# A change to a kernel

A Trainium2 kernel in raw Bass. Each change is traced through the code before it is run; then its result is given, and at the end why.

## The inputs

From the reference program:

~~~python
kernel_name = 'mk_xattn_ffn_d1_seqx_r8_371e19'
~~~

The reference program's inputs, by name, type and shape:

~~~text
x: float32 [32, 64, 128]
ctx_1024: float32 [32, 64, 128]
L0_xattn_Wq: float32 [128, 128]
L0_xattn_bq: float32 [128]
L0_xattn_Wk: float32 [128, 128]
L0_xattn_bk: float32 [128]
L0_xattn_Wv: float32 [128, 128]
L0_xattn_bv: float32 [128]
L0_ffn_gate_w: float32 [128, 8]
L0_ffn_gate_b: float32 [8]
L0_ffn_w1: float32 [8, 128, 1024]
L0_ffn_b1: float32 [8, 1024]
L0_ffn_w2: float32 [8, 512, 128]
L0_ffn_b2: float32 [8, 128]
~~~

## The kernel

This version passes the check below. Parts that the changes do not touch are left out, as marked.

~~~python
from contextlib import ExitStack
import numpy as np
import concourse.bass as bass
from concourse import mybir
F32 = mybir.dt.float32
F32R = mybir.dt.float32r
BF16 = mybir.dt.bfloat16
I32 = mybir.dt.int32
ALU = mybir.AluOpType
ACT = mybir.ActivationFunctionType
AX = mybir.AxisListType.X
P = 128
BATCH, SEQ, D = 32, 64, 128
TOK = BATCH * SEQ
NT = TOK // P
G = NT // 2
SLOTS = SEQ // 2
E = 8
FF = 512
FC = FF // P
CH = 2
XT = 256
MAX_TILES = (CH * TOK - E) // XT + E
HALVES = XT // P
AHEAD = 3
NCOL = HALVES * (MAX_TILES + AHEAD)
HOT_STARTS = (0, NT // 2, NT, CH * NT - NT // 2, CH * NT - NT // 4)
HOT_PARTS = tuple(zip(HOT_STARTS, HOT_STARTS[1:] + (CH * NT,)))
QUAD = D // 4
NEG = -3.0e38
LN_EPS = 1e-5
LOGISTIC_R, LOGISTIC_N = 3.9, 10
_W = [("ident", 128), ("fwd", 2 * 128), ("alt", 2 * 2), ("wave", 1), ("dc", 128), ("pick", 3),
      ("inv", 2 * 3 * 128), ("tri", 128), ("ones", 128), ("iota", 128), ("pcol", 1), ("choice", CH * NT),
      ("rev", E), ("steps", E), ("reset", E * NT), ("dummy", NCOL)]
COL, _at = {}, 0
# ... lines 37 to 39 left out
NCONST = _at
NFIRST = COL["inv"][0]
FROM_RE = {(0, 0, 0): (0, 1), (0, 0, 1): (2, 1), (1, 0, 0): (2, -1), (1, 0, 1): (0, 1),
           (0, 1, 0): (1, 1), (0, 1, 1): (3, 1), (1, 1, 0): (3, 1), (1, 1, 1): (1, -1)}
FROM_IM = {(0, 0, 0): (1, -1), (0, 0, 1): (3, -1), (1, 0, 0): (3, -1), (1, 0, 1): (1, 1),
           (0, 1, 0): (0, 1), (0, 1, 1): (2, 1), (1, 1, 0): (2, -1), (1, 1, 1): (0, 1)}
def constants():
# ... lines 47 to 51 left out
    def put(name, v):
        c[:, COL[name][0]:COL[name][1]] = np.asarray(v, np.float64).reshape(P, -1)
    s, k = np.arange(SEQ), np.arange(SLOTS)
    ang = 2 * np.pi * np.outer(s, k) / SEQ
    fwd = np.zeros((P, 2, 2, SLOTS))
# ... lines 57 to 60 left out
    alt = np.zeros((P, 2))
# ... lines 62 to 78 left out
    wave = np.sin(alpha * lam) * np.cos(-2.0 * lam + beta * lam ** 2)
    put("wave", np.tile(1.0 + 0.1 * wave, 2))
# ... lines 81 to 83 left out
    put("iota", np.tile(np.arange(P), (P, 1)))
    put("pcol", np.arange(P))
    put("choice", np.tile(1 + np.arange(CH * NT), (P, 1)))
    put("rev", np.tile(E - np.arange(E), (P, 1)))
    put("steps", np.tile(XT * np.arange(E), (P, 1)))
    reset = np.ones((P, E, NT))
    reset[:, :, 0] = 0
    put("reset", reset)
    put("dummy", P + CH * TOK + P * np.arange(NCOL)[None, :] + np.arange(P)[:, None])
    put("dc", np.tile(SEQ * (np.arange(P) % SLOTS == 0), (P, 1)))
    put("pick", np.eye(P)[:, :3])
    nyq = np.zeros((BATCH, NT, P))
    for b in range(BATCH):
        nyq[b, b // 2, (b % 2) * SEQ:(b % 2 + 1) * SEQ] = (-1.0) ** s * cubed[SLOTS].real / SEQ
    return c.astype(np.float32), nyq.reshape(BATCH, -1).astype(np.float32), float(mem_scale)
class Steps:
    def __init__(self, eng, sem):
        self.eng, self.sem, self.n, self.base = eng, sem, 0, 0
    def done(self, ins):
        ins.then_inc(self.sem, 1)
        self.n += 1
    def settle(self):
        self.eng.wait_ge(self.sem, self.base + self.n)
    def enter(self, at, per_body):
        self.start, self.per_body = self.n, per_body
        self.base, self.n = self.start + at * per_body, 0
    def leave(self, times):
        assert self.n == self.per_body, (self.n, self.per_body)
        self.base, self.n = 0, self.start + times * self.per_body
def build(nc, x, ctx_in, wq, bq, wk, bk, wv, bv, gate_w, gate_b, w1, b1, w2, b2, cst, nyq, out, mem_scale):
    xn_dram = nc.dram_tensor("xn_rows", [TOK, D], F32, kind="Internal").ap()
    y_rows = CH * TOK + P * NCOL
    y_dram = nc.dram_tensor("y_rows", [y_rows, D], F32, kind="Internal").ap()
    tiles = lambda ap: ap.rearrange("(t p) d -> p t d", p=P)
    x_t, ctx_t, out_t, xn_t = tiles(x), tiles(ctx_in), tiles(out), tiles(xn_dram)
    with ExitStack() as ctx:
        def sb(name, shape, dt=F32):
            return ctx.enter_context(nc.sbuf_tensor(name, shape, dt))
        def sem(name):
            return ctx.enter_context(nc.semaphore(name))
        const = sb("const", [P, NCONST])
        shared_a = sb("shared_a", [P, NT * P])
        nyq_inv = shared_a
# ... lines 127 to 129 left out
        x1_sb = sb("x1_sb", [P, NT, D])
        w_raw = sb("w_raw", [P, 3, D])
        basis = sb("basis", [P, 3, 2, 2 * D])
        bias3 = sb("bias3", [3, 3, D])
        shared_b = sb("shared_b", [P, CH * NT * NCOL])
        bsplit = shared_b[0:3, 0:4 * 3 * D].rearrange("p (n d) -> p n d", n=4)
        bhalf = sb("bhalf", [3, 3, 3 * D], BF16)
        bbasis = sb("bbasis", [P, 3, 2 * D], BF16)
        dc3 = sb("dc3", [P, P], BF16)
        gw_sb = sb("gw_sb", [P, E])
        gb_sb = sb("gb_sb", [P, 1, E])
        w1_hi = sb("w1_hi", [P, E, 2 * FF], F32R)
        w1_lo = sb("w1_lo", [P, E, 2 * FF], F32R)
        w1_spare = sb("w1_spare", [P, 2, 2 * FF])
        w2_sb = sb("w2_sb", [P, E * FC, D])
        w1_raw = [x1_sb[:].rearrange("p (e t) d -> p e (t d)", e=2), w1_spare[:],
                  w2_sb[:].rearrange("p (e n) d -> p e (n d)", e=4)]
        b1_rows = sb("b1_rows", [E * 2 * FC, P])
        b2_sb = sb("b2_sb", [P, E, D])
        b1_col = sb("b1_col", [P, E * 2 * FC])
        stats = sb("stats", [P, NT, 6])
        tok = sb("tok", [P, 16, NT])
# ... lines 152 to 165 left out
        sums_n = sb("sums_n", [P, 2, 64])
# ... lines 167 to 176 left out
        tri_b = sb("tri_b", [P, P], BF16)
        ones_b = sb("ones_b", [P, P], BF16)
# ... lines 179 to 182 left out
        iota_b = sb("iota_b", [P, P], BF16)
        choice_b = sb("choice_b", [P, CH * NT], BF16)
# ... lines 185 to 199 left out
        bank = ctx.enter_context(nc.psum_tensor("bank", [P, 8, 512], F32))
        def C(name, rows=P):
            return const[0:rows, COL[name][0]:COL[name][1]]
        def sums_from(m2, s):
            n0 = m2[:, 0].rearrange("p q (c d) -> p q c d", d=QUAD)
            n1 = m2[:, 1].rearrange("p q (c d) -> p q c d", d=QUAD)
            add = s.rearrange("p (q r d) -> p q r d", q=2, d=QUAD)[:, :, 0:5:4]
            sub = s[:, 3 * QUAD:9 * QUAD].rearrange("p (q r d) -> p q r d", q=2, d=QUAD)[:, :, 0:3:2]
            return (add, n0[:, :, ::-1], n1), (sub, n0[:, ::-1, ::-1], n1[:, ::-1])
        const_in, rest_in, ctx_in_s, w_in, small_in = (sem(n) for n in ("const_in", "rest_in", "ctx_in", "w_in", "small_in"))
        x_in = [sem(f"x_in{c}") for c in range(2)]
        bias_in, b1_in, w1_hi_ready, w1_ready = (sem(n) for n in ("bias_in", "b1_in", "w1_hi_ready", "w1_ready"))
        w1_in = [sem(f"w1_in{i}") for i in range(3)]
        w2_in, nyq_in, padded = sem("w2_in"), sem("nyq_in"), sem("padded")
        w_turned, basis_ready, parts_ready, bias_ready, b1_turned, b1_ready = (
            sem(n) for n in ("w_turned", "basis_ready", "parts_ready", "bias_ready", "b1_turned", "b1_ready"))
# ... lines 216 to 221 left out
        dft_done, spec_ready, proj_done, prod1_ready, half1_ready, prod2_ready, half2_ready, sums_ready, att_done, x1_ready = (
            sem(n) for n in ("dft_done", "spec_ready", "proj_done", "prod1_ready", "half1_ready", "prod2_ready",
                             "half2_ready", "sums_ready", "att_done", "x1_ready"))
# ... lines 225 to 239 left out
        def _(sp):
            for c in range(2):
                sp.dma_start(x_sb[:, 8 * c:8 * c + 8, :], x_t[:, 8 * c:8 * c + 8, :]).then_inc(x_in[c], 16)
            sp.dma_start(ctx_sb[:], ctx_t).then_inc(ctx_in_s, 16)
            sp.dma_start(const[:, NFIRST:], cst[:, NFIRST:]).then_inc(rest_in, 16)
            sp.wait_ge(padded, 4)
            sp.dma_start(nyq_inv[0:BATCH, :], nyq).then_inc(nyq_in, 16)
            sp.wait_ge(small_in, 48)
            for i, (first, end) in enumerate(((0, 2), (2, 4), (4, E))):
                sp.dma_start(w1_raw[i], w1[first:end].rearrange("e d h -> d e h")).then_inc(w1_in[i], 16)
            for c in range(4):
                sp.wait_ge(xn_ready, 4 * (c + 1))
                sp.dma_start(xn_t[:, 4 * c:4 * c + 4, :], q_sb[:, 4 * c:4 * c + 4, :]).then_inc(xn_out, 16)
            sp.wait_ge(w1_ready, E)
            sp.dma_start(w2_sb[:], w2.rearrange("e (c f) d -> f (e c) d", f=P)).then_inc(w2_in, 16)
            sp.wait_ge(bounds_ready, 1)
            last = sp.value_load(bounds[0:1, E - 1:E], min_val=E, max_val=MAX_TILES)
            for h in range(HALVES):
                sp.wait_ge(scattered[0][h], ((last + 1) // 2) * 16 + 16)
                sp.wait_ge(scattered[1][h], (last // 2) * 16 + 32)
            sp.wait_ge(xn_out, 64)
            y_back = y_dram[0:CH * TOK].rearrange("(c t p) d -> p c t d", p=P, c=CH)
            for c in range(4):
                for j in range(CH):
                    sp.dma_start(y_in[:, j, 4 * c:4 * c + 4, :], y_back[:, j, 4 * c:4 * c + 4, :]).then_inc(y_in_s[c], 16)
            for c in range(4):
                sp.wait_ge(res_ready, c + 1)
                sp.dma_start(out_t[:, 4 * c:4 * c + 4, :], res[:, 4 * c:4 * c + 4, :]).then_inc(out_done, 16)
            sp.wait_ge(out_done, 64)
        @block.scalar
        def _(a):
            a.dma_start(const[:, 0:NFIRST], cst[:, 0:NFIRST]).then_inc(const_in, 16)
            for i, b in enumerate((bq, bk, bv)):
                a.dma_start(bias3[:, i, :], b.partition_broadcast(3)).then_inc(bias_in, 16)
            for i, w in enumerate((wq, wk, wv)):
                a.dma_start(w_raw[:, i, :], w).then_inc(w_in, 16)
            a.dma_start(b1_rows[:], b1.rearrange("e (c f) -> (e c) f", f=P)).then_inc(b1_in, 16)
            a.dma_start(b2_sb[:].rearrange("p e d -> p (e d)"),
                        b2.rearrange("e d -> (e d)").partition_broadcast(P)).then_inc(small_in, 16)
            a.dma_start(gw_sb[:], gate_w).then_inc(small_in, 16)
            a.dma_start(gb_sb[:, 0, :], gate_b.partition_broadcast(P)).then_inc(small_in, 16)
            a.wait_ge(var_ready, 1)
            nc.scalar.activation(tok[:, 3, :], tok[:, 2, :], ACT.Sqrt).then_inc(sd_ready, 1)
            nc.scalar.activation(tok[:, 6, :], tok[:, 1, :], ACT.Sqrt, scale=float(D)).then_inc(sd_ready, 1)
            nc.scalar.activation(taken_a[:], tok[0:1, 2, 0:1], ACT.Exp)
            a.wait_ge(norm_ready, 1)
# ... lines 286 to 288 left out
            def to_basis(m, table):
                for (r, ri, c), (part, sign) in table.items():
                    at = r * 128 + ri * 64 + c * QUAD
                    nc.scalar.activation(basis[:, :, m, at:at + QUAD], turned[:, :, part * QUAD:(part + 1) * QUAD],
                                         ACT.Copy, scale=float(sign)).then_inc(basis_ready, 1)
            to_basis(0, FROM_RE)
            to_basis(1, FROM_IM)
            def high_parts(i):
                a.wait_ge(w1_in[i], 16)
                for j in range(2):
                    nc.scalar.activation(w1_hi[:, 2 * i + j, :], w1_raw[i][:, j, :], ACT.Copy).then_inc(w1_hi_ready, 1)
            high_parts(0)
            a.wait_ge(scale_ready, 1)
            def normalise(tiles):
                for t in tiles:
                    nc.scalar.activation(q_sb[:, t, :], x_sb[:, t, :], ACT.Identity,
                                         bias=tok[:, 10, t:t + 1], scale=tok[:, 9, t:t + 1]).then_inc(q_ready, 1)
            def keep_spectra(g, par):
                a.wait_ge(dft_done, g + 1)
                nc.scalar.activation(spec[:, par].rearrange("p s r n -> p (s r n)"), bank[:, par, :],
                                     ACT.Copy).then_inc(spec_ready, 1)
            def keep_q(g, par):
                a.wait_ge(proj_done, g + 1)
                nc.scalar.activation(q_basis[:, par, :], bank[:, 2 + par, 0:256], ACT.Copy).then_inc(q_basis_ready, 1)
            normalise(range(0, 4))
            keep_spectra(0, 0)
            normalise(range(4, 8))
            keep_spectra(1, 1)
            keep_q(0, 0)
            normalise(range(8, 12))
            keep_q(1, 1)
            normalise(range(12, NT))
            keep_spectra(2, 0)
            a.wait_ge(nyq_dft, 1)
            nc.scalar.activation(spec_n[:], bank[:, 7, 0:2 * BATCH], ACT.Copy).then_inc(nyq_spec, 1)
            a.wait_ge(nyq_proj, 1)
            nc.scalar.activation(q_n[:], bank[0:BATCH, 6, 0:128], ACT.Copy).then_inc(nyq_q, 1)
            high_parts(1)
            a.wait_ge(w1_in[2], 16)
            with a.Fori(1, G // 2 - 1) as i:
                for par in range(2):
                    keep_q(2 * i + par, par)
                    keep_spectra(2 * i + par + 1, 1 - par)
                    nc.scalar.activation(w1_hi[:, bass.ds(2 * i + par + 2, 1), :], w1_raw[2][:, bass.ds(2 * i + par - 2, 1), :],
                                         ACT.Copy).then_inc(w1_hi_ready, 1)
            keep_q(G - 2, 0)
            keep_spectra(G - 1, 1)
            keep_q(G - 1, 1)
            def keep_xnT(b):
                a.wait_ge(xn_turned, b + 1)
                nc.scalar.activation(xnT[:, 4 * b:4 * b + 4, :].rearrange("p t n -> p (t n)"), bank[:, b, :],
                                     ACT.Copy).then_inc(xnT_first, 1)
# ... lines 341 to 359 left out
            def keep_xT_hi(n):
                a.wait_ge(xT_turned, n + 1)
                nc.scalar.activation(xT_hi[:], bank[:, 4, 0:XT], ACT.Copy).then_inc(xT_hi_ready, 1)
# ... lines 363 to 380 left out
        def _(v):
            st = Steps(v, v_step)
            def op(fn, *args, **kw):
                if st.n:
                    st.settle()
                st.done(fn(*args, **kw))
            tt, ts, stt, cp = nc.vector.tensor_tensor, nc.vector.tensor_scalar, nc.vector.scalar_tensor_tensor, nc.vector.tensor_copy
            def ln_moments(part):
                me, mo, ve, vo = (stats[:, part, j] for j in (1, 4, 2, 5))
                st.done(tt(tok[:, 0, part], me, mo, ALU.add))
                st.done(tt(tok[:, 1, part], me, mo, ALU.subtract))
                st.done(tt(tok[:, 2, part], ve, vo, ALU.add))
                st.settle()
                st.done(ts(tok[:, 0, part], tok[:, 0, part], 0.5, None, ALU.mult))
                st.done(tt(tok[:, 1, part], tok[:, 1, part], tok[:, 1, part], ALU.mult))
                op(stt, tok[:, 1, part], tok[:, 1, part], D / 4.0, tok[:, 2, part], ALU.mult, ALU.add)
                st.settle()
                st.done(ts(tok[:, 2, part], tok[:, 1, part], 1.0 / D, LN_EPS, ALU.mult, ALU.add))
                return ts(tok[:, 1, part], tok[:, 1, part], 1.0 / D, None, ALU.mult)
            def ln_rstd(part):
                st.done(nc.vector.reciprocal(tok[:, 4, part], tok[:, 3, part]))
                op(tt, tok[:, 5, part], tok[:, 4, part], tok[:, 4, part], ALU.mult)
                op(tt, tok[:, 5, part], tok[:, 5, part], tok[:, 2, part], ALU.mult)
                op(ts, tok[:, 5, part], tok[:, 5, part], -0.5, 1.5, ALU.mult, ALU.add)
                op(tt, tok[:, 4, part], tok[:, 4, part], tok[:, 5, part], ALU.mult)
            every = slice(0, NT)
            for pad in (dc3[:], bbasis[:].rearrange("p s d -> p (s d)"), nyq_inv[:],
                        sums_n[:].rearrange("p q n -> p (q n)")):
                nc.vector.memset(pad, 0.0).then_inc(padded, 1)
            v.wait_ge(padded, 4)
            for c in range(2):
                v.wait_ge(x_in[c], 16)
                for t in range(8 * c, 8 * c + 8):
                    st.done(nc.vector.bn_stats(stats[:, t, :], x_sb[:, t, :]))
            st.settle()
            ln_moments(every).then_inc(var_ready, 1)
            v.wait_ge(var_ready, 1)
            v.wait_ge(sd_ready, 2)
            ln_rstd(every)
            st.settle()
            tt(tok[:, 5, :], tok[:, 4, :], tok[:, 6, :], ALU.mult).then_inc(norm_ready, 1)
            v.wait_ge(exp_ready, 1)
            op(ts, tok[:, 8, :], tok[:, 7, :], 1.0, None, ALU.add)
            op(nc.vector.reciprocal, tok[:, 8, :], tok[:, 8, :])
            for _ in range(LOGISTIC_N):
                op(ts, tok[:, 7, :], tok[:, 8, :], -1.0, 1.0, ALU.mult, ALU.add)
                op(stt, tok[:, 8, :], tok[:, 8, :], LOGISTIC_R, tok[:, 7, :], ALU.mult, ALU.mult)
            op(ts, tok[:, 8, :], tok[:, 8, :], 0.1, 0.95, ALU.mult, ALU.add)
            v.wait_ge(const_in, 16)
            op(stt, tok[:, 9, :], tok[:, 8, :], C("wave"), tok[:, 4, :], ALU.mult, ALU.mult)
            st.settle()
            stt(tok[:, 10, :], tok[:, 9, :], -1.0, tok[:, 0, :], ALU.mult, ALU.mult).then_inc(scale_ready, 1)
            st.done(cp(dc3[0:3, :], C("dc", 3)))
            v.wait_ge(parts_ready, 1)
            parts = bsplit[:, 2, :].rearrange("p (s d) -> p s d", s=3)
            for (r, ri, c), (part, sign) in FROM_RE.items():
                at = r * 128 + ri * 64 + c * QUAD
                ts(bbasis[0:3, :, at:at + QUAD], parts[:, :, part * QUAD:(part + 1) * QUAD], float(sign), None,
                   ALU.mult).then_inc(bias_ready, 1)
            v.wait_ge(b1_turned, 1)
            cp(b1_col[:], bank[:, 5, 0:E * 2 * FC]).then_inc(b1_ready, 1)
            v.wait_ge(rest_in, 16)
            st.done(cp(tri_b[:], C("tri")))
            st.done(cp(ones_b[:], C("ones")))
            st.done(cp(iota_b[:], C("iota")))
            st.done(cp(choice_b[:], C("choice")))
            def multiply(left, right, prod, rows=P):
                n = prod.shape[1]
                for j in range(2):
                    l = left[:, :, j * QUAD:(j + 1) * QUAD].unsqueeze(2).to_broadcast([rows, n, 4, QUAD])
                    r = right[:, 128 * j:128 * j + 128].rearrange("p (m c) -> p m c", c=QUAD).unsqueeze(
                        1).to_broadcast([rows, n, 4, QUAD])
                    o = prod[:, :, 128 * j:128 * j + 128].rearrange("p n (m c) -> p n m c", c=QUAD)
                    last = tt(o, l, r, ALU.mult)
                return last
            def combine(half, dst):
                h = half[:].rearrange("p (i q) n -> p i q n", i=2)
                st.done(tt(dst[:, :, 0, :], h[:, :, 0, 0:64], h[:, :, 1, 64:128], ALU.subtract))
                st.done(tt(dst[:, :, 1, :], h[:, :, 0, 64:128], h[:, :, 1, 0:64], ALU.add))
            def residual(g, par):
                v.wait_ge(att_done, g + 1)
                pair = bass.ds(2 * g, 2)
                tt(x1_sb[:, pair, :], x_sb[:, pair, :], bank[:, 6 + par, 0:256].rearrange("p (t d) -> p t d", t=2),
                   ALU.add).then_inc(x1_ready, 1)
            def residual_stats(g):
                v.wait_ge(x1_ready, g + 1)
                for j in range(2):
                    st.done(nc.vector.bn_stats(stats[:, bass.ds(2 * g + j, 1), :], x1_sb[:, bass.ds(2 * g + j, 1), :]))
            def finish(g, par):
                v.wait_ge(half2_ready, g + 1)
                combine(half2, mat2)
            def finish_sums(g, par):
                (o, n0, n1), (o2, m0, m1) = sums_from(mat2, sums[:, par])
                tt(o, n0, n1, ALU.add)
                tt(o2, m0, m1, ALU.subtract).then_inc(sums_ready, 1)
            def stage(g, par, residuals, has_before=True, beside=None):
                qk = bank[:, 2 + par, :].rearrange("p (s n) -> p s n", s=2)
                left = q_basis[:, par, :].rearrange("p (n d) -> p n d", n=4)
                v.wait_ge(q_basis_ready, g + 1)
                multiply(left, qk[:, 1, :], prod1).then_inc(prod1_ready, 1)
                if has_before:
                    finish(g - 1, 1 - par)
                for r, p in residuals:
                    residual(r, p)
                if has_before:
                    st.settle()
                    finish_sums(g - 1, 1 - par)
                if beside:
                    beside()
                v.wait_ge(half1_ready, g + 1)
                combine(half1, mat)
                for r, p in residuals:
                    residual_stats(r)
                st.settle()
                multiply(mat[:].rearrange("p i q d -> p (i q) d"), bank[:, 4 + par, 0:256], prod2).then_inc(prod2_ready, 1)
            STAGE_STEPS = 2 + 2 + 2
            stage(0, 0, [], has_before=False)
            stage(1, 1, [])
            def combine_n(dst):
                st.done(tt(half_n[:], prod_n[:, :, 0:128], prod_n[:, :, 128:256], ALU.add))
                st.settle()
                tt(dst[:, 0, :], half_n[:, 0, 0:64], half_n[:, 1, 64:128], ALU.subtract).then_inc(nyq_sums, 1)
                tt(dst[:, 1, :], half_n[:, 0, 64:128], half_n[:, 1, 0:64], ALU.add).then_inc(nyq_sums, 1)
# ... lines 504 to 507 left out
            def nyquist_v():
                v.wait_ge(nyq_sums, 2)
                st.done(multiply(mat_n, bank[0:BATCH, 7, 128:384], prod_n, BATCH))
            stage(2, 0, [], beside=nyquist_v)
            st.settle()
            combine_n(sums_n[0:BATCH])
            v.wait_ge(w1_ready, 2)
            stage(3, 1, [(0, 0), (1, 1)])
            with v.Fori(2, G // 2) as i:
                st.enter(i - 2, 2 * STAGE_STEPS)
                for par in range(2):
                    g = 2 * i + par
                    stage(g, par, [(g - 2, par)])
                st.leave(G // 2 - 2)
            first = slice(0, NT - 4)
            rest = slice(NT - 4, NT)
            st.settle()
            ln_moments(first).then_inc(var2_ready, 1)
            finish(G - 1, 1)
            st.settle()
            finish_sums(G - 1, 1)
            def scale2(part, n):
                v.wait_ge(var2_ready, n)
                v.wait_ge(sd2_ready, n)
                ln_rstd(part)
                st.settle()
                stt(tok[:, 10, part], tok[:, 4, part], -1.0, tok[:, 0, part], ALU.mult, ALU.mult).then_inc(scale2_ready, 1)
# ... lines 535 to 542 left out
            def keep_xnT(b):
                v.wait_ge(xn_turned, b + 1)
                cp(xnT[:, 4 * b:4 * b + 4, :].rearrange("p t n -> p (t n)"), bank[:, b, :]).then_inc(xnT_ready, 1)
            keep_xnT(2)
            HALF = NT // 2
# ... lines 548 to 550 left out
            def choose(part, src, best, onehot):
                op(nc.vector.tensor_reduce, best, src, AX, ALU.max)
                op(tt, rt[:, 0, part], src, wide(best), ALU.is_equal)
                op(tt, rt[:, 1, part], rt[:, 0, part], rev, ALU.mult)
                op(nc.vector.tensor_reduce, tok[:, 14, part], rt[:, 1, part], AX, ALU.max)
                op(tt, onehot, rev, wide(tok[:, 14, part]), ALU.is_equal)
# ... lines 557 to 579 left out
            op(nc.vector.tensor_tensor_scan, ex[:, 2, :], C("ones")[:, 0:E], ex[:, 1, :], 0.0, ALU.mult, ALU.add)
# ... lines 581 to 625 left out
            def keep_xT(n):
                v.wait_ge(xT_hi_ready, n + 1)
                tt(xT_lo[:], bank[:, 4, 0:XT], xT_hi[:].bitcast(F32), ALU.subtract).then_inc(xT_ready, 1)
            def move_x(n):
                cp(x_now[:], xg[:, bass.ds(n % 2, 1)].rearrange("p o h d -> p (o h) d")).then_inc(x_moved, 1)
# ... lines 631 to 668 left out
        def _(p):
            st = Steps(p, p_step)
            tt = nc.gpsimd.tensor_tensor
            p.wait_ge(bias_in, 48)
            p.wait_ge(const_in, 16)
            flat = bias3[:, :, :].rearrange("p s d -> p (s d)")
            copy = nc.gpsimd.tensor_copy
            pick = lambda i: C("pick", 3)[:, i:i + 1].to_broadcast([3, 3 * D])
            def chain(fn, *args):
                if st.n:
                    st.settle()
                st.done(fn(*args))
            chain(copy, bhalf[:, 0, :], flat)
            chain(tt, bsplit[:, 0, :], flat, bhalf[:, 0, :], ALU.subtract)
            chain(copy, bhalf[:, 1, :], bsplit[:, 0, :])
            chain(tt, bsplit[:, 1, :], bsplit[:, 0, :], bhalf[:, 1, :], ALU.subtract)
            chain(tt, bsplit[:, 0, :], bhalf[:, 0, :], pick(0), ALU.mult)
            chain(tt, bsplit[:, 2, :], bhalf[:, 1, :], pick(1), ALU.mult)
            chain(tt, bsplit[:, 3, :], bsplit[:, 1, :], pick(2), ALU.mult)
            chain(tt, bsplit[:, 0, :], bsplit[:, 0, :], bsplit[:, 2, :], ALU.add)
            st.settle()
            tt(bsplit[:, 2, :], bsplit[:, 0, :], bsplit[:, 3, :], ALU.add).then_inc(parts_ready, 1)
            def low_parts(experts):
                for e in experts:
                    i = min(e // 2, 2)
                    p.wait_ge(w1_in[i], 16)
                    p.wait_ge(w1_hi_ready, e + 1)
                    tt(w1_lo[:, e, :], w1_raw[i][:, e - 2 * i, :], w1_hi[:, e, :].bitcast(F32), ALU.subtract).then_inc(w1_ready, 1)
            low_parts(range(2))
            def add_halves(g):
                p.wait_ge(prod1_ready, g + 1)
                tt(half1[:], prod1[:, :, 0:128], prod1[:, :, 128:256], ALU.add).then_inc(half1_ready, 1)
                p.wait_ge(prod2_ready, g + 1)
                tt(half2[:], prod2[:, :, 0:128], prod2[:, :, 128:256], ALU.add).then_inc(half2_ready, 1)
            add_halves(0)
            add_halves(1)
            with p.Fori(2, G) as g:
                add_halves(g)
            low_parts(range(2, E))
            for n, (par, h) in enumerate((par, h) for par, h in ((0, 0), (0, 1), (1, 0), (1, 1), (1, 0), (1, 1))):
                at = CH * TOK + P * HALVES * MAX_TILES + 32 * n
                p.dma_start(y_dram[at:at + 32], const[0:32, 0:D]).then_inc(scattered[par][h], 16)
            for j in range(CH):
                n = slice(j * NT, (j + 1) * NT)
# ... lines 713 to 718 left out
            def take_waits(cell):
                tt(taken[:, cell:cell + 1], C("pcol", 1), C("pcol", 1), ALU.add)
            def gather(par, offsets):
                for h in range(HALVES):
                    nc.gpsimd.indirect_dma_start(
                        out=xg[:, par, h, :], out_offset=None, in_=xn_dram,
                        in_offset=bass.IndirectOffsetOnAxis(ap=offsets[:, h:h + 1], axis=0)).then_inc(gathered[par][h], 16)
            def take_lists(t, par, pair):
                p.wait_ge(x_moved, t + 2)
                for h in range(HALVES):
                    p.wait_ge(scattered[par][h], 16 * pair + 16 * (1 + par))
                nc.gpsimd.tensor_copy(lists_now[:, par], lists_all[:, bass.ds(t + AHEAD, 1)].rearrange(
                    "p o k h -> p (o k) h")).then_inc(lists_taken, 1)
                p.wait_ge(lists_taken, t + 1)
            def scatter(t, par):
                p.wait_ge(y_ready, t + 2)
                take_waits(1)
                for h in range(HALVES):
                    nc.gpsimd.indirect_dma_start(
                        out=y_dram, out_offset=bass.IndirectOffsetOnAxis(ap=lists_now[:, par, 1, h:h + 1], axis=0),
                        in_=y_sb[:, par, h, :], in_offset=None).then_inc(scattered[par][h], 16)
# ... lines 740 to 756 left out
        def _(pe):
            pe.sem_inc(act_ready, FC)
            pe.sem_inc(down_done, 1)
            pe.sem_inc(y_ready, 1)
            mm, tr = nc.tensor.matmul, nc.tensor.transpose
            ident = C("ident")
            pe.wait_ge(const_in, 16)
            pe.wait_ge(w_in, 48)
            for i in range(3):
                last = tr(bank[:, 6, i * D:(i + 1) * D], w_raw[:, i, :], ident)
            last.then_inc(w_turned, 1)
            pe.wait_ge(b1_in, 16)
            tr(bank[:, 5, 0:E * 2 * FC], b1_rows[:], ident[0:E * 2 * FC, 0:E * 2 * FC]).then_inc(b1_turned, 1)
            def nyquist(s, src, tiles):
                for t in tiles:
                    if s == 0:
                        pe.wait_ge(q_ready, t + 1)
                    last = mm(bank[:, 7, s * BATCH + 2 * t:s * BATCH + 2 * t + 2], src[:, t, :],
                              C("alt")[:, 2 * s:2 * s + 2], start=True, stop=True, skip_group_check=True)
                return last
            pe.wait_ge(ctx_in_s, 16)
            nyquist(1, ctx_sb, range(NT))
            def dft(g):
                if g >= 2:
                    pe.wait_ge(spec_ready, g - 1)
                y = bank[:, g % 2, :].rearrange("p (s r n) -> p s r n", s=2, r=2)
                for s, src in ((1, ctx_sb), (0, q_sb)):
                    if s == 0:
                        pe.wait_ge(q_ready, 2 * g + 2)
                    for j in range(2):
                        last = mm(y[:, s, :, 64 * j:64 * j + 64], src[:, 2 * g + j, :],
                                  C("fwd")[:, 128 * s:128 * s + 128].rearrange("p (r n) -> p r n", r=2), start=True, stop=True)
                last.then_inc(dft_done, 1)
            def project(g):
                if g >= 2:
                    pe.wait_ge(prod2_ready, g - 1)
                pe.wait_ge(spec_ready, g + 1)
                par = g % 2
                mm(bank[:, 2 + par, :], dc3[:], bbasis[:, 0:2, :].rearrange("p s d -> p (s d)"), start=True, stop=False,
                   skip_group_check=True)
                mm(bank[:, 4 + par, 0:256], dc3[:], bbasis[:, 2, :], start=True, stop=False, skip_group_check=True)
                for i in range(3):
                    dst = bank[:, 2 + par, 256 * i:256 * i + 256] if i < 2 else bank[:, 4 + par, 0:256]
                    src = spec[:, par, min(i, 1)]
                    mm(dst, src[:, 0], basis[:, i, 0, :], start=False, stop=False, skip_group_check=True)
                    last = mm(dst, src[:, 1], basis[:, i, 1, :], start=False, stop=True, skip_group_check=True)
                last.then_inc(proj_done, 1)
# ... lines 804 to 818 left out
            dft(0)
            nyquist(0, q_sb, range(0, 4))
            pe.wait_ge(basis_ready, 16)
            pe.wait_ge(bias_ready, 8)
            project(0)
            dft(1)
            nyquist(0, q_sb, range(4, 8))
            pe.wait_ge(b1_ready, 1)
            project(1)
            dft(2)
# ... lines 829 to 850 left out
            def turn_xn(tiles):
                for t in tiles:
                    pe.wait_ge(xn_ready, t + 1)
                    last = tr(bank[:, t // 4, (t % 4) * P:(t % 4 + 1) * P], q_sb[:, t, :], ident)
                    if t % 4 == 3:
                        last.then_inc(xn_turned, 1)
            def gate(tiles):
                for t in tiles:
                    if t < NT // 2:
                        pe.wait_ge(xnT_first, t // 4 + 1)
                    else:
                        pe.wait_ge(xnT_ready, t // 4 - 1)
                    mm(bank[:, 4 + t // (NT // 2), t * E:(t + 1) * E], xnT[:, t, :], gw_sb[:], start=True, stop=True).then_inc(gate_done, 1)
# ... lines 864 to 883 left out
            def turn_x():
                for h in range(HALVES):
                    last = tr(bank[:, 4, h * P:(h + 1) * P], x_now[:, h, :], ident)
                last.then_inc(xT_turned, 1)
            def keep_warm(times):
                for _ in range(times):
                    mm(bank[:, 0, 0:256], ident, C("fwd"), start=True, stop=True)
            keep_warm(8)
            pe.wait_ge(x_moved, 1)
            turn_x()
            keep_warm(2)
            pe.wait_ge(w1_ready, E)
            pe.wait_ge(w2_in, 16)
            for e in range(E):
# ... lines 898 to 917 left out
_INS = ["x", "ctx_1024", "L0_xattn_Wq", "L0_xattn_bq", "L0_xattn_Wk", "L0_xattn_bk", "L0_xattn_Wv", "L0_xattn_bv",
        "L0_ffn_gate_w", "L0_ffn_gate_b", "L0_ffn_w1", "L0_ffn_b1", "L0_ffn_w2", "L0_ffn_b2"]
def kernel(**inputs):
# ... lines 921 to 924 left out
    for name in _INS:
# ... lines 926 to 929 left out
        args.append(nc.dram_tensor(f"in_{name}", arr.shape, mybir.dt.from_np(arr.dtype), kind="ExternalInput").ap())
    cst, nyq, mem_scale = constants()
    for name, arr in (("const_table", cst), ("const_nyquist", nyq)):
        arrays[name] = arr
        args.append(nc.dram_tensor(name, arr.shape, F32, kind="ExternalInput").ap())
    out = nc.dram_tensor("out_0", (TOK, D), F32, kind="ExternalOutput").ap()
# ... lines 936 to 939 left out
~~~

## The check

Each version is built for the chip and then run in the instruction-level simulator with its race detector on. The run must end, and the outputs must be finite and agree with the reference within bounds. A version can fail by a data race, a semaphore race, a deadlock, NaN or inf, wrong values, a read of memory that it has not written, or a refusal by the build. The simulator fills memory that was never written with NaN and refuses most reads of bytes that still belong to an earlier tile.

## Change 1, to the kernel above

~~~diff
--- before.py
+++ after.py
@@ -30,7 +30,7 @@
 NEG = -3.0e38
 LN_EPS = 1e-5
 LOGISTIC_R, LOGISTIC_N = 3.9, 10
-_W = [("ident", 128), ("fwd", 2 * 128), ("alt", 2 * 2), ("wave", 1), ("dc", 128), ("pick", 3),
+_W = [("ident", 128), ("fwd", 2 * 128), ("alt", 2 * 2), ("wave", 1), ("dc", 3 * 128),
       ("inv", 2 * 3 * 128), ("tri", 128), ("ones", 128), ("iota", 128), ("pcol", 1), ("choice", CH * NT),
       ("rev", E), ("steps", E), ("reset", E * NT), ("dummy", NCOL)]
 COL, _at = {}, 0
@@ -90,8 +90,11 @@
     reset[:, :, 0] = 0
     put("reset", reset)
     put("dummy", P + CH * TOK + P * np.arange(NCOL)[None, :] + np.arange(P)[:, None])
-    put("dc", np.tile(SEQ * (np.arange(P) % SLOTS == 0), (P, 1)))
-    put("pick", np.eye(P)[:, :3])
+    dc = np.zeros((P, 3, P))
+    for part in range(3):
+        for i in range(3):
+            dc[3 * part + i, i] = SEQ * (np.arange(P) % SLOTS == 0)
+    put("dc", dc)
     nyq = np.zeros((BATCH, NT, P))
     for b in range(BATCH):
         nyq[b, b // 2, (b % 2) * SEQ:(b % 2 + 1) * SEQ] = (-1.0) ** s * cubed[SLOTS].real / SEQ
@@ -130,20 +133,22 @@
         x1_sb = sb("x1_sb", [P, NT, D])
         w_raw = sb("w_raw", [P, 3, D])
         basis = sb("basis", [P, 3, 2, 2 * D])
-        bias3 = sb("bias3", [3, 3, D])
+        bias_col = sb("bias_col", [P, 3])
+        bias_part = sb("bias_part", [P, 9], BF16)
+        bias_rest = sb("bias_rest", [P, 3])
+        ident_b = sb("ident_b", [P, P], BF16)
+        warm = sb("warm", [P, 2 * D], BF16)
         shared_b = sb("shared_b", [P, CH * NT * NCOL])
-        bsplit = shared_b[0:3, 0:4 * 3 * D].rearrange("p (n d) -> p n d", n=4)
-        bhalf = sb("bhalf", [3, 3, 3 * D], BF16)
-        bbasis = sb("bbasis", [P, 3, 2 * D], BF16)
-        dc3 = sb("dc3", [P, P], BF16)
+        bbasis = sb("bbasis", [P, 2 * D], BF16)
+        dc9 = sb("dc9", [P, 3, P], BF16)
         gw_sb = sb("gw_sb", [P, E])
         gb_sb = sb("gb_sb", [P, 1, E])
         w1_hi = sb("w1_hi", [P, E, 2 * FF], F32R)
         w1_lo = sb("w1_lo", [P, E, 2 * FF], F32R)
         w1_spare = sb("w1_spare", [P, 2, 2 * FF])
         w2_sb = sb("w2_sb", [P, E * FC, D])
-        w1_raw = [x1_sb[:].rearrange("p (e t) d -> p e (t d)", e=2), w1_spare[:],
-                  w2_sb[:].rearrange("p (e n) d -> p e (n d)", e=4)]
+        w1_late = w2_sb[:].rearrange("p (e n) d -> p e (n d)", e=4)
+        w1_pair = [x1_sb[:].rearrange("p (e t) d -> p e (t d)", e=2), w1_spare[:], w1_late[:, 0:2], w1_late[:, 2:4]]
         b1_rows = sb("b1_rows", [E * 2 * FC, P])
         b2_sb = sb("b2_sb", [P, E, D])
         b1_col = sb("b1_col", [P, E * 2 * FC])
@@ -209,7 +214,8 @@
         const_in, rest_in, ctx_in_s, w_in, small_in = (sem(n) for n in ("const_in", "rest_in", "ctx_in", "w_in", "small_in"))
         x_in = [sem(f"x_in{c}") for c in range(2)]
         bias_in, b1_in, w1_hi_ready, w1_ready = (sem(n) for n in ("bias_in", "b1_in", "w1_hi_ready", "w1_ready"))
-        w1_in = [sem(f"w1_in{i}") for i in range(3)]
+        w1_in = [sem(f"w1_in{i}") for i in range(4)]
+        ident_ready, bias_split, warm_ready, w1_first_hi = (sem(n) for n in ("ident_ready", "bias_split", "warm_ready", "w1_first_hi"))
         w2_in, nyq_in, padded = sem("w2_in"), sem("nyq_in"), sem("padded")
         w_turned, basis_ready, parts_ready, bias_ready, b1_turned, b1_ready = (
             sem(n) for n in ("w_turned", "basis_ready", "parts_ready", "bias_ready", "b1_turned", "b1_ready"))
@@ -241,12 +247,14 @@
             for c in range(2):
                 sp.dma_start(x_sb[:, 8 * c:8 * c + 8, :], x_t[:, 8 * c:8 * c + 8, :]).then_inc(x_in[c], 16)
             sp.dma_start(ctx_sb[:], ctx_t).then_inc(ctx_in_s, 16)
+            sp.dma_start(w1_pair[0], w1[0:2].rearrange("e d h -> d e h")).then_inc(w1_in[0], 16)
             sp.dma_start(const[:, NFIRST:], cst[:, NFIRST:]).then_inc(rest_in, 16)
-            sp.wait_ge(padded, 4)
+            sp.wait_ge(padded, 3)
             sp.dma_start(nyq_inv[0:BATCH, :], nyq).then_inc(nyq_in, 16)
-            sp.wait_ge(small_in, 48)
-            for i, (first, end) in enumerate(((0, 2), (2, 4), (4, E))):
-                sp.dma_start(w1_raw[i], w1[first:end].rearrange("e d h -> d e h")).then_inc(w1_in[i], 16)
+            for i in range(1, 4):
+                sp.dma_start(w1_pair[i], w1[2 * i:2 * i + 2].rearrange("e d h -> d e h")).then_inc(w1_in[i], 16)
+            sp.dma_start(b2_sb[:].rearrange("p e d -> p (e d)"),
+                         b2.rearrange("e d -> (e d)").partition_broadcast(P)).then_inc(small_in, 16)
             for c in range(4):
                 sp.wait_ge(xn_ready, 4 * (c + 1))
                 sp.dma_start(xn_t[:, 4 * c:4 * c + 4, :], q_sb[:, 4 * c:4 * c + 4, :]).then_inc(xn_out, 16)
@@ -269,13 +277,11 @@
         @block.scalar
         def _(a):
             a.dma_start(const[:, 0:NFIRST], cst[:, 0:NFIRST]).then_inc(const_in, 16)
-            for i, b in enumerate((bq, bk, bv)):
-                a.dma_start(bias3[:, i, :], b.partition_broadcast(3)).then_inc(bias_in, 16)
             for i, w in enumerate((wq, wk, wv)):
                 a.dma_start(w_raw[:, i, :], w).then_inc(w_in, 16)
+            for i, b in enumerate((bq, bk, bv)):
+                a.dma_start(bias_col[:, i:i + 1], b.unsqueeze(1)).then_inc(bias_in, 16)
             a.dma_start(b1_rows[:], b1.rearrange("e (c f) -> (e c) f", f=P)).then_inc(b1_in, 16)
-            a.dma_start(b2_sb[:].rearrange("p e d -> p (e d)"),
-                        b2.rearrange("e d -> (e d)").partition_broadcast(P)).then_inc(small_in, 16)
             a.dma_start(gw_sb[:], gate_w).then_inc(small_in, 16)
             a.dma_start(gb_sb[:, 0, :], gate_b.partition_broadcast(P)).then_inc(small_in, 16)
             a.wait_ge(var_ready, 1)
@@ -293,11 +299,10 @@
                                          ACT.Copy, scale=float(sign)).then_inc(basis_ready, 1)
             to_basis(0, FROM_RE)
             to_basis(1, FROM_IM)
-            def high_parts(i):
-                a.wait_ge(w1_in[i], 16)
-                for j in range(2):
-                    nc.scalar.activation(w1_hi[:, 2 * i + j, :], w1_raw[i][:, j, :], ACT.Copy).then_inc(w1_hi_ready, 1)
-            high_parts(0)
+            def high_part(e):
+                if e % 2 == 0:
+                    a.wait_ge(w1_in[e // 2], 16)
+                nc.scalar.activation(w1_hi[:, e, :], w1_pair[e // 2][:, e % 2, :], ACT.Copy).then_inc(w1_hi_ready, 1)
             a.wait_ge(scale_ready, 1)
             def normalise(tiles):
                 for t in tiles:
@@ -313,8 +318,8 @@
             normalise(range(0, 4))
             keep_spectra(0, 0)
             normalise(range(4, 8))
+            keep_q(0, 0)
             keep_spectra(1, 1)
-            keep_q(0, 0)
             normalise(range(8, 12))
             keep_q(1, 1)
             normalise(range(12, NT))
@@ -323,14 +328,12 @@
             nc.scalar.activation(spec_n[:], bank[:, 7, 0:2 * BATCH], ACT.Copy).then_inc(nyq_spec, 1)
             a.wait_ge(nyq_proj, 1)
             nc.scalar.activation(q_n[:], bank[0:BATCH, 6, 0:128], ACT.Copy).then_inc(nyq_q, 1)
-            high_parts(1)
-            a.wait_ge(w1_in[2], 16)
-            with a.Fori(1, G // 2 - 1) as i:
-                for par in range(2):
-                    keep_q(2 * i + par, par)
-                    keep_spectra(2 * i + par + 1, 1 - par)
-                    nc.scalar.activation(w1_hi[:, bass.ds(2 * i + par + 2, 1), :], w1_raw[2][:, bass.ds(2 * i + par - 2, 1), :],
-                                         ACT.Copy).then_inc(w1_hi_ready, 1)
+            for e in range(2, 4):
+                high_part(e)
+            for g in range(2, G - 2):
+                keep_q(g, g % 2)
+                keep_spectra(g + 1, 1 - g % 2)
+                high_part(g + 2)
             keep_q(G - 2, 0)
             keep_spectra(G - 1, 1)
             keep_q(G - 1, 1)
@@ -404,16 +407,19 @@
                 op(ts, tok[:, 5, part], tok[:, 5, part], -0.5, 1.5, ALU.mult, ALU.add)
                 op(tt, tok[:, 4, part], tok[:, 4, part], tok[:, 5, part], ALU.mult)
             every = slice(0, NT)
-            for pad in (dc3[:], bbasis[:].rearrange("p s d -> p (s d)"), nyq_inv[:],
-                        sums_n[:].rearrange("p q n -> p (q n)")):
+            nc.vector.memset(warm[:], 0.0).then_inc(warm_ready, 1)
+            for pad in (bbasis[:], nyq_inv[:], sums_n[:].rearrange("p q n -> p (q n)")):
                 nc.vector.memset(pad, 0.0).then_inc(padded, 1)
-            v.wait_ge(padded, 4)
+            v.wait_ge(padded, 3)
             for c in range(2):
                 v.wait_ge(x_in[c], 16)
                 for t in range(8 * c, 8 * c + 8):
                     st.done(nc.vector.bn_stats(stats[:, t, :], x_sb[:, t, :]))
             st.settle()
             ln_moments(every).then_inc(var_ready, 1)
+            v.wait_ge(const_in, 16)
+            cp(ident_b[:], C("ident")).then_inc(ident_ready, 1)
+            cp(dc9[:].rearrange("p i n -> p (i n)"), C("dc")).then_inc(bias_ready, 1)
             v.wait_ge(var_ready, 1)
             v.wait_ge(sd_ready, 2)
             ln_rstd(every)
@@ -422,28 +428,33 @@
             v.wait_ge(exp_ready, 1)
             op(ts, tok[:, 8, :], tok[:, 7, :], 1.0, None, ALU.add)
             op(nc.vector.reciprocal, tok[:, 8, :], tok[:, 8, :])
-            for _ in range(LOGISTIC_N):
-                op(ts, tok[:, 7, :], tok[:, 8, :], -1.0, 1.0, ALU.mult, ALU.add)
-                op(stt, tok[:, 8, :], tok[:, 8, :], LOGISTIC_R, tok[:, 7, :], ALU.mult, ALU.mult)
-            op(ts, tok[:, 8, :], tok[:, 8, :], 0.1, 0.95, ALU.mult, ALU.add)
-            v.wait_ge(const_in, 16)
+            op(ts, tok[:, 7, :], tok[:, 8, :], -1.0, 1.0, ALU.mult, ALU.add)
+            op(stt, tok[:, 8, :], tok[:, 8, :], -LOGISTIC_R * LOGISTIC_R, tok[:, 7, :], ALU.mult, ALU.mult)
+            for _ in range(LOGISTIC_N - 1):
+                op(stt, tok[:, 8, :], tok[:, 8, :], LOGISTIC_R, tok[:, 8, :], ALU.add, ALU.mult)
+            op(ts, tok[:, 8, :], tok[:, 8, :], -0.1 / LOGISTIC_R, 0.95, ALU.mult, ALU.add)
             op(stt, tok[:, 9, :], tok[:, 8, :], C("wave"), tok[:, 4, :], ALU.mult, ALU.mult)
             st.settle()
             stt(tok[:, 10, :], tok[:, 9, :], -1.0, tok[:, 0, :], ALU.mult, ALU.mult).then_inc(scale_ready, 1)
-            st.done(cp(dc3[0:3, :], C("dc", 3)))
             v.wait_ge(parts_ready, 1)
-            parts = bsplit[:, 2, :].rearrange("p (s d) -> p s d", s=3)
+            parts = bank[0:9, 5, 128:256]
             for (r, ri, c), (part, sign) in FROM_RE.items():
                 at = r * 128 + ri * 64 + c * QUAD
-                ts(bbasis[0:3, :, at:at + QUAD], parts[:, :, part * QUAD:(part + 1) * QUAD], float(sign), None,
+                ts(bbasis[0:9, at:at + QUAD], parts[:, part * QUAD:(part + 1) * QUAD], float(sign), None,
                    ALU.mult).then_inc(bias_ready, 1)
             v.wait_ge(b1_turned, 1)
             cp(b1_col[:], bank[:, 5, 0:E * 2 * FC]).then_inc(b1_ready, 1)
-            v.wait_ge(rest_in, 16)
-            st.done(cp(tri_b[:], C("tri")))
-            st.done(cp(ones_b[:], C("ones")))
-            st.done(cp(iota_b[:], C("iota")))
-            st.done(cp(choice_b[:], C("choice")))
+            def low_part(e):
+                if e < 2:
+                    v.wait_ge(w1_first_hi, e + 1)
+                else:
+                    v.wait_ge(w1_hi_ready, e - 1)
+                tt(w1_lo[:, e, :], w1_pair[e // 2][:, e % 2, :], w1_hi[:, e, :].bitcast(F32), ALU.subtract).then_inc(w1_ready, 1)
+            v.wait_ge(w1_in[0], 16)
+            for e in range(2):
+                cp(w1_hi[:, e, :], w1_pair[0][:, e, :]).then_inc(w1_first_hi, 1)
+            for e in range(2):
+                low_part(e)
             def multiply(left, right, prod, rows=P):
                 n = prod.shape[1]
                 for j in range(2):
@@ -512,13 +523,17 @@
             st.settle()
             combine_n(sums_n[0:BATCH])
             v.wait_ge(w1_ready, 2)
+            low_part(2)
             stage(3, 1, [(0, 0), (1, 1)])
-            with v.Fori(2, G // 2) as i:
-                st.enter(i - 2, 2 * STAGE_STEPS)
-                for par in range(2):
-                    g = 2 * i + par
-                    stage(g, par, [(g - 2, par)])
-                st.leave(G // 2 - 2)
+            low_part(3)
+            v.wait_ge(rest_in, 16)
+            st.done(cp(tri_b[:], C("tri")))
+            st.done(cp(ones_b[:], C("ones")))
+            st.done(cp(iota_b[:], C("iota")))
+            st.done(cp(choice_b[:], C("choice")))
+            for g in range(4, G):
+                stage(g, g % 2, [(g - 2, g % 2)])
+                low_part(g)
             first = slice(0, NT - 4)
             rest = slice(NT - 4, NT)
             st.settle()
@@ -670,31 +685,16 @@
             st = Steps(p, p_step)
             tt = nc.gpsimd.tensor_tensor
             p.wait_ge(bias_in, 48)
-            p.wait_ge(const_in, 16)
-            flat = bias3[:, :, :].rearrange("p s d -> p (s d)")
             copy = nc.gpsimd.tensor_copy
-            pick = lambda i: C("pick", 3)[:, i:i + 1].to_broadcast([3, 3 * D])
             def chain(fn, *args):
                 if st.n:
                     st.settle()
                 st.done(fn(*args))
-            chain(copy, bhalf[:, 0, :], flat)
-            chain(tt, bsplit[:, 0, :], flat, bhalf[:, 0, :], ALU.subtract)
-            chain(copy, bhalf[:, 1, :], bsplit[:, 0, :])
-            chain(tt, bsplit[:, 1, :], bsplit[:, 0, :], bhalf[:, 1, :], ALU.subtract)
-            chain(tt, bsplit[:, 0, :], bhalf[:, 0, :], pick(0), ALU.mult)
-            chain(tt, bsplit[:, 2, :], bhalf[:, 1, :], pick(1), ALU.mult)
-            chain(tt, bsplit[:, 3, :], bsplit[:, 1, :], pick(2), ALU.mult)
-            chain(tt, bsplit[:, 0, :], bsplit[:, 0, :], bsplit[:, 2, :], ALU.add)
-            st.settle()
-            tt(bsplit[:, 2, :], bsplit[:, 0, :], bsplit[:, 3, :], ALU.add).then_inc(parts_ready, 1)
-            def low_parts(experts):
-                for e in experts:
-                    i = min(e // 2, 2)
-                    p.wait_ge(w1_in[i], 16)
-                    p.wait_ge(w1_hi_ready, e + 1)
-                    tt(w1_lo[:, e, :], w1_raw[i][:, e - 2 * i, :], w1_hi[:, e, :].bitcast(F32), ALU.subtract).then_inc(w1_ready, 1)
-            low_parts(range(2))
+            chain(copy, bias_part[:, 0:3], bias_col[:])
+            chain(tt, bias_rest[:], bias_col[:], bias_part[:, 0:3], ALU.subtract)
+            chain(copy, bias_part[:, 3:6], bias_rest[:])
+            st.settle()
+            tt(bias_part[:, 6:9], bias_rest[:], bias_part[:, 3:6], ALU.subtract).then_inc(bias_split, 1)
             def add_halves(g):
                 p.wait_ge(prod1_ready, g + 1)
                 tt(half1[:], prod1[:, :, 0:128], prod1[:, :, 128:256], ALU.add).then_inc(half1_ready, 1)
@@ -704,7 +704,6 @@
             add_halves(1)
             with p.Fori(2, G) as g:
                 add_halves(g)
-            low_parts(range(2, E))
             for n, (par, h) in enumerate((par, h) for par, h in ((0, 0), (0, 1), (1, 0), (1, 1), (1, 0), (1, 1))):
                 at = CH * TOK + P * HALVES * MAX_TILES + 32 * n
                 p.dma_start(y_dram[at:at + 32], const[0:32, 0:D]).then_inc(scattered[par][h], 16)
@@ -760,13 +759,16 @@
             pe.sem_inc(y_ready, 1)
             mm, tr = nc.tensor.matmul, nc.tensor.transpose
             ident = C("ident")
+            def keep_warm(times):
+                for _ in range(times):
+                    mm(bank[:, 0, 0:256], warm[:, 0:P], warm[:], start=True, stop=True)
+            pe.wait_ge(warm_ready, 1)
+            keep_warm(36)
             pe.wait_ge(const_in, 16)
             pe.wait_ge(w_in, 48)
             for i in range(3):
                 last = tr(bank[:, 6, i * D:(i + 1) * D], w_raw[:, i, :], ident)
             last.then_inc(w_turned, 1)
-            pe.wait_ge(b1_in, 16)
-            tr(bank[:, 5, 0:E * 2 * FC], b1_rows[:], ident[0:E * 2 * FC, 0:E * 2 * FC]).then_inc(b1_turned, 1)
             def nyquist(s, src, tiles):
                 for t in tiles:
                     if s == 0:
@@ -774,8 +776,13 @@
                     last = mm(bank[:, 7, s * BATCH + 2 * t:s * BATCH + 2 * t + 2], src[:, t, :],
                               C("alt")[:, 2 * s:2 * s + 2], start=True, stop=True, skip_group_check=True)
                 return last
+            pe.wait_ge(bias_split, 1)
+            pe.wait_ge(ident_ready, 1)
+            mm(bank[0:9, 5, 128:256], bias_part[:], ident_b[:], start=True, stop=True, skip_group_check=True).then_inc(parts_ready, 1)
             pe.wait_ge(ctx_in_s, 16)
             nyquist(1, ctx_sb, range(NT))
+            pe.wait_ge(b1_in, 16)
+            tr(bank[:, 5, 0:E * 2 * FC], b1_rows[:], ident[0:E * 2 * FC, 0:E * 2 * FC]).then_inc(b1_turned, 1)
             def dft(g):
                 if g >= 2:
                     pe.wait_ge(spec_ready, g - 1)
@@ -792,9 +799,9 @@
                     pe.wait_ge(prod2_ready, g - 1)
                 pe.wait_ge(spec_ready, g + 1)
                 par = g % 2
-                mm(bank[:, 2 + par, :], dc3[:], bbasis[:, 0:2, :].rearrange("p s d -> p (s d)"), start=True, stop=False,
-                   skip_group_check=True)
-                mm(bank[:, 4 + par, 0:256], dc3[:], bbasis[:, 2, :], start=True, stop=False, skip_group_check=True)
+                for i in range(3):
+                    dst = bank[:, 2 + par, 256 * i:256 * i + 256] if i < 2 else bank[:, 4 + par, 0:256]
+                    mm(dst, dc9[:, i, :], bbasis[:], start=True, stop=False, skip_group_check=True)
                 for i in range(3):
                     dst = bank[:, 2 + par, 256 * i:256 * i + 256] if i < 2 else bank[:, 4 + par, 0:256]
                     src = spec[:, par, min(i, 1)]
@@ -819,7 +826,7 @@
             dft(0)
             nyquist(0, q_sb, range(0, 4))
             pe.wait_ge(basis_ready, 16)
-            pe.wait_ge(bias_ready, 8)
+            pe.wait_ge(bias_ready, 9)
             project(0)
             dft(1)
             nyquist(0, q_sb, range(4, 8))
@@ -885,13 +892,13 @@
                 for h in range(HALVES):
                     last = tr(bank[:, 4, h * P:(h + 1) * P], x_now[:, h, :], ident)
                 last.then_inc(xT_turned, 1)
-            def keep_warm(times):
+            def heat(times):
                 for _ in range(times):
                     mm(bank[:, 0, 0:256], ident, C("fwd"), start=True, stop=True)
-            keep_warm(8)
+            heat(8)
             pe.wait_ge(x_moved, 1)
             turn_x()
-            keep_warm(2)
+            heat(2)
             pe.wait_ge(w1_ready, E)
             pe.wait_ge(w2_in, 16)
             for e in range(E):
~~~

### Trace

1. Hunks in order.
- `_W`: "dc" becomes 3*128 wide and "pick" is dropped. `constants()` fills `dc[3*part+i, i]`.
- Buffers: `bias3`, `bsplit`, `bhalf`, `dc3` go. `bias_col`, `bias_part`, `bias_rest`, `ident_b`, `warm`, `dc9` come. `bbasis` shrinks to [P, 256]. `w1_raw` becomes `w1_pair` with four entries.
- Semaphores: `w1_in` has 4, plus `ident_ready`, `bias_split`, `warm_ready`, `w1_first_hi`.
- SP: `w1_pair[0]` loads early, `padded` waits for 3, the `small_in` wait goes, and `b2_sb` loads here.
- ACT: bias DMAs into columns; `high_part(e)` for e = 2..7; `keep_q(0, 0)` moves ahead of `keep_spectra(1, 1)`; the Fori is unrolled.
- DVE: memsets, `ident_b`, `dc9`, the rewritten logistic, `parts` from bank 5, `low_part(e)`, unrolled stages.
- Pool: a new bias split; `low_parts` goes.
- PE: warm-up in bank 0, the parts matmul in bank 5 columns 128:256, the b1 transpose moved, three bias matmuls in `project`, `bias_ready` 9, `heat`.

2. Bias split. Pool waits for `bias_in` 48 (three DMAs of 16), then writes `bias_part` 0:3, `bias_rest`, 3:6 and 6:9, settling between each pair. The last increments `bias_split`. PE waits for it and for `ident_ready`, then forms `bias_part.T @ ident_b`, 9 rows by 128. Row 3*part+i holds part `part` of bias i. `dc9` row 3*part+i is nonzero only in slice i, so the selection agrees. The value 64 is exact in bf16. Rows 9..127 of `bbasis` are zeroed by the memset and rows of `dc9` come from the table, so nothing unwritten is read.

3. `bias_ready`: one from `dc9`, eight from the FROM_RE entries, nine in all, all from DVE. PE waits for 9. The `bbasis` memset precedes them through `v.wait_ge(padded, 3)`, and three pads exist. SP also waits for 3 before `nyq_inv`. The counts agree.

4. w1 high and low parts. G = 8. DVE makes high parts 0 and 1, and `low_part(0)`, `low_part(1)` wait for `w1_first_hi` 1 and 2. ACT makes 2, 3, then g = 2..5 gives 4..7: six increments. `low_part(e)` waits for e-1: e = 2 needs 1, e = 7 needs 6. DVE calls e = 2, 3, then 4..7, so `w1_ready` reaches 8. SP waits for E = 8 before overwriting `w2_sb`, after the last read of `w1_pair[3]`. `x1_sb` is first written by `residual` in stage 3, after `v.wait_ge(w1_ready, 2)`. Those reuses close.

5. Does `low_part(4)` after stage 4 wait on something DVE has yet to do? `high_part(4)` on ACT follows `keep_q(2)` and `keep_spectra(3)`. These need `project(2)` and `dft(3)`, which stage 3 and stage 4 already depend on. For e = 7, `high_part(7)` follows `keep_spectra(6)`, which stage 7 also lies beyond. No cycle appears in the printed lines. The PE loop is partly left out.

6. Logistic. With u = -R·t, t' = R·t(1-t) gives u' = u(R+u). The first `stt` uses -R·R·t(1-t) = -R·t', then nine updates `(u + R) * u`, then `-0.1/R * u + 0.95` = 0.1·t + 0.95. Ten iterations as before; the only difference is rounding.

7. `small_in`. SP used to wait for 48 before loading w1, which could have ordered `gw_sb` and `b2_sb` behind `w1_ready`. The total is still 48. The printed readers show no wait on it: `gate` reads `gw_sb` after xnT waits only. Any direct wait would stand in the left-out lines, so this stays undecided.

8. Bank 5. PE writes columns 128:256 and increments `parts_ready`. DVE reads `bank[0:9, 5, 128:256]` only after the scale chain. Meanwhile PE passes `ctx_in_s` and `b1_in` and transposes into `bank[:, 5, 0:64]`. Does PE wait for DVE's eight reads? Neither semaphore comes from DVE. The bytes are disjoint, but the bank and quadrant 0 are shared. The Trainium skill's PSUM page says two engines in one bank and quadrant at once collide even at disjoint columns. Nothing orders the pair. On a usual schedule b1 arrives well before the scale chain ends, so actual overlap is possible, not certain. `project(1)` is safe: it waits for `b1_ready`, issued after those reads.

9. The bias matmuls in `project`, g = 0, par = 0:
- i = 0: `mm(bank[:, 2, 0:256], dc9[:, 0], bbasis, start=True)` puts the q bias in columns 0:256 and sets their bits.
- i = 1: `mm(bank[:, 2, 256:512], ..., start=True)` writes the same bank and all four quadrants.
- i = 2: bank 4, alone there.

The PSUM page states that a first-flag matmul clears the written bits over the whole 2 KiB bank on the quadrants written, not just its own columns. After i = 1, columns 0:256 keep the q bias as data with their bits clear.

10. Next comes `mm(dst, src[:, 0], basis[:, 0, 0, :], start=False)` into columns 0:256. The bits are clear, so it overwrites: the q bias is gone. The second, with `src[:, 1]`, adds onto that. Columns 256:512 have bits set and keep the k bias; bank 4 keeps the v bias. The old code wrote all 512 columns with one `start=True` matmul, so q and k bits were both set before accumulation. `skip_group_check=True` only silences the group check. The same happens at g = 1 in bank 3 and for every g through 7.

11. Does anything restore the bias? `keep_q` copies `bank[:, 2 + par, 0:256]` straight to `q_basis`, and `stage` multiplies it with k. Nothing printed adds it later. The lost term is 64·bq on the DC rows (slot 0 of each batch), which feeds attention, x1 and then expert choice. The value of `bq` is not shown; if zero, the loss would be invisible.

12. Other places. The warm-up in bank 0 reads `warm` after `warm_ready` and precedes `dft(0)` on PE. `keep_q(0, 0)` before `keep_spectra(1, 1)` waits for `project(0)`, which needs only `spec_ready` 1 and the first tiles. F32R output by a DVE copy is fp32 width in SBUF. The `tri_b` group moves behind `rest_in` before stage 4 and settles within later steps.

13. Weighing. The lost q bias happens on every schedule, finite and silent, visible in the comparison if `bq` is nonzero. The unordered bank 5 pair is next: it may be reported as a bank conflict, but its bytes are disjoint and overlap in time is unlikely. The `small_in` ordering rests on unseen lines. The forecast is a run that ends with finite but wrong values.

Verdict before the run: it gives wrong values (chance of passing: 17 in 100).

### Result

The version failed with a data race.

~~~text
PsumBankConflict: PSUM bank conflict (core 0): PE WRITE(bank) and the earlier DVE READ(bank) both use PSUM bank 5, partitions 0-31, and nothing orders them: the earlier instruction is DVE instruction #60 and engine PE is only synchronized with DVE instructions through #29.
Prior Instruction I-672 : DVE TensorScalarPtr out=[dt.bfloat16@bbasis_set+224:[[256, 9], [1, 32]]] in=[dt.float32@bank_set+2720:[[4096, 9], [1, 32]], -1] op0=AluOpType.mult reverse0=False op1=AluOpType.bypass reverse1=False apply_transpose=False is_tensor_scalar_addr=False is_scalar_tensor_tensor=False is_tensor_tensor_scan=False negate_second_output=False  update:S[bias_ready]++1
Current Instruction I-2019 :  PE Matmult wait:S[b1_in]>=16 out=[dt.float32@bank_set+2560:[[4096, 128], [1, 64]]] in=[dt.float32@const_set:[[2154, 64], [1, 64]], dt.float32@b1_rows_set:[[128, 64], [1, 128]]] start_tensor_calc=True stop_tensor_calc=True is_transpose=True tile_size=(64, 128) tile_position=(0, 0)  update:S[b1_turned]++1
~~~

## Trying a fix

Step 8 found it: I-2019, the b1 transpose, waits only for `b1_in`; PE knows DVE through #29, while I-672, #60, reads bank 5. PE needs all nine `bias_ready` counts first. Steps 9 and 10 hold too: at i = 1, `start=True` loses the q bias.

~~~diff
--- before.py
+++ after.py
@@ -782,4 +782,5 @@
             pe.wait_ge(ctx_in_s, 16)
             nyquist(1, ctx_sb, range(NT))
+            pe.wait_ge(bias_ready, 9)
             pe.wait_ge(b1_in, 16)
             tr(bank[:, 5, 0:E * 2 * FC], b1_rows[:], ident[0:E * 2 * FC, 0:E * 2 * FC]).then_inc(b1_turned, 1)
@@ -802,5 +803,5 @@
                 for i in range(3):
                     dst = bank[:, 2 + par, 256 * i:256 * i + 256] if i < 2 else bank[:, 4 + par, 0:256]
-                    mm(dst, dc9[:, i, :], bbasis[:], start=True, stop=False, skip_group_check=True)
+                    mm(dst, dc9[:, i, :], bbasis[:], start=i != 1, stop=False, skip_group_check=True)
                 for i in range(3):
                     dst = bank[:, 2 + par, 256 * i:256 * i + 256] if i < 2 else bank[:, 4 + par, 0:256]
~~~

Nine increments cover `dc9` and all eight reads of bank 5, and none needs the b1 transpose, so no cycle appears in the printed lines. In `project`, i = 0 clears the bank's bits; i = 1 then overwrites its clear columns and leaves the q bias marked. The risk left is in unprinted lines: readers of `gw_sb`, `b2_sb` or the `inv` table may have relied on the old `small_in` and `rest_in` waits. Chance of passing: 77 in 100.

The patched version passed the check.

The pass confirms that the `bias_ready` wait orders bank 5, and it exposed no missing `small_in` or `rest_in` order; the patched version was not run on a chip. The patch cures the fault but gives up an overlap: the transpose and `dft(0)` now follow the eight `ts`. Moving the transpose below PE's later `bias_ready` wait would also serve. `start=i != 1` rests on the bit rule; no run tested it alone.

## Why change 1 failed

The deciding rule, in the message and the Trainium skill's PSUM page, is that bank and quadrant count, not bytes. In the first kernel the parts lay in SBUF (`bsplit`), so DVE's eight reads used no PSUM. A chip would be harmed when the accesses overlap in time: the page gives `PSUM_COLLISION` and mostly wrong reads. If they do not overlap, disjoint columns do no harm.

The trace in hindsight. Step 8 found the real pair and wrote "Nothing orders the pair". Step 13 then ranked it second because "its bytes are disjoint and overlap in time is unlikely". That weighed timing, while the check rejects any unordered pair. It also set aside the rule that step 8 had cited, that disjoint columns still collide. Step 12 also said that `project(0)` "needs only `spec_ready` 1 and the first tiles"; it also follows `pe.wait_ge(basis_ready, 16)` and `pe.wait_ge(bias_ready, 9)`, a slip that did not bear on this result.

Steps 9 and 10 hold by the PSUM page. No run compared outputs with the q bias lost: the failing version stopped at the bank conflict, the patched version already keeps the bias, and `bq` is not shown. Step 7 rightly left `small_in` undecided; the patched version passed without a new wait there.

To carry over. When a change puts a second PSUM use into a bank, list the waits between the accesses of different engines there, reads and writes alike, by bank and quadrant. Where one of the two writes, as here, an absent order ranks as a certain fault under this race detector, ahead of wrong values.
